# Windowed attention, MLP, channel mix, selective scan and a routed expert

A Trainium2 kernel in raw Bass, and a series of changes to it. Each change is traced through the code, then its result is given.

The kernel runs each sequence in groups of 512 positions through the stages head, front, middle, scan and back, and then a route and an expert stage per batch entry. Each engine has one generator per stage, and `run` steps all of them through the same list `order`. The tensor engine fills eight PSUM banks. The scalar and vector engines drain them, GpSimd does elementwise work in SBUF, and the sync engine issues the DMAs. Bank reuse is ordered by `filled` and `drained`, and most of the rest by counted semaphores whose targets `Sem.at` derives from `CREDIT`, the stage index and a per-stage count. In the middle stage a short convolution turns x into xc, and the scan stage streams rows of delta and u back from DRAM through rings of SBUF slots.

## The inputs

The reference program's inputs, by name, type and shape:

~~~text
L0_attn_x: float32 [8, 1024, 256]
L0_attn_w_qkv: float32 [768, 256]
L0_attn_w_o: float32 [256, 256]
L0_attn_ln1_g: float32 [256]
L0_attn_ln1_b: float32 [256]
L0_attn_ln2_g: float32 [256]
L0_attn_ln2_b: float32 [256]
L0_attn_mlp_w1: float32 [1024, 256]
L0_attn_mlp_b1: float32 [1024]
L0_attn_mlp_w2: float32 [256, 1024]
L0_attn_mlp_b2: float32 [256]
L0_ffn_W_r: float32 [256, 256]
L0_ffn_W_k: float32 [256, 256]
L0_ffn_W_v: float32 [256, 256]
L0_ffn_mu_r: float32 [256]
L0_ffn_mu_k: float32 [256]
L1_attn_in_proj_w: float32 [1024, 256]
L1_attn_conv_w: float32 [512, 1, 4]
L1_attn_x_proj_w: float32 [96, 512]
L1_attn_dt_proj_w: float32 [512, 64]
L1_attn_dt_proj_b: float32 [512]
L1_attn_A_log: float32 [512, 16]
L1_attn_D: float32 [512]
L1_attn_out_proj_w: float32 [256, 512]
L1_ffn_Wr: float32 [256, 8]
L1_ffn_br: float32 [8]
L1_ffn_W1: float32 [8, 256, 1024]
L1_ffn_b1: float32 [8, 1024]
L1_ffn_W2: float32 [8, 1024, 256]
L1_ffn_b2: float32 [8, 256]
~~~

## The kernel

This version passes the check below. Parts that the changes do not touch are left out, as marked.

~~~python
from contextlib import ExitStack
import concourse.bass as bass
from concourse import mybir
ALU = mybir.AluOpType
ACT = mybir.ActivationFunctionType
AX = mybir.AxisListType
F32 = mybir.dt.float32
BF16 = mybir.dt.bfloat16
U32 = mybir.dt.uint32
P = 128
CREDIT = 4
class Sem:
    def __init__(self, nc, ctx, name, per=1, step=1):
        self.sem = ctx.enter_context(nc.semaphore(name))
        self.per, self.step = per, step
    def at(self, i, k=1):
        return self.sem, (CREDIT + i * self.per + k) * self.step
class Use:
    def __init__(self, bank, n, f):
        self.bank, self.n, self.f = bank, n, f
ATT, LAG, RING = 2.2, 2, 4
QUAD = 4
AHEAD, SUM_AT, GATE_AT = 4, 3, 4
TILES = 64
VECTOR_TILE = 3
STEPS = {
    "head": [3] * 4,
    "front": [4] + [1] * 4 + [1.5] * 2 + [ATT] * (32 + LAG + 1)
    + [3, 3, 3, 4, 4, 4, 3.5, 3.5, 3, 4, 10, 2, 2, 3, 3, 3, 3],
    "middle": [1.7] * 8 + [3.4] * 4 + [4] + [1] * 4 + [4, 4],
    "scan": [1.5] * (TILES + GATE_AT),
    "back": [3.5, 3.5, 3, 3, 3],
    "route": [10],
    "expert": ([1.7] * 8 + [7] * 2) * 2,
}
ATT0 = 7
AFTER = ATT0 + 32 + LAG + 1
def uses_of(stage, step):
# ... lines 39 to 65 left out
        }.get(step - AFTER, [])
    if stage == "middle":
        if step < 4:
            return [(f"x{step}", (2, 3, 0, 1)[step])]
        if step < 8:
            return [(f"z{step - 4}", (6, 7, 2, 3)[step - 4])]
        if step < 12:
            return [(f"c{step - 8}", (0, 1, 6, 7)[step - 8])]
        if step == 12:
            return [("low", 2)]
        if step < 17:
            return [(f"dt{step - 13}", (3, 0, 1, 6)[step - 13])]
        return []
    if stage == "scan":
        out = [("c", 7), ("b", 7)] if step == 0 else []
        if step == 0:
            out += [("d0", 4), ("d1", 5)]
# ... lines 83 to 120 left out
def build_block_stack(nc, d):
    BATCH, SEQ, D = d["x"].shape
    KD = D // P
    GT = 4
    G = GT * P
    GROUPS = SEQ // G
    HEADS, HD = 16, 16
    WINDOW = 128
    FF = d["mlp_w1T"].shape[1]
    KF = FF // P
    ED = d["out_wT"].shape[0]
    KE = ED // P
    NS = d["A_log"].shape[1]
    RANK = d["dt_wT"].shape[0]
    TAPS = d["conv_w"].shape[1]
    EXPERTS, _, MFF = d["W1"].shape
    KM = MFF // P
    EPS = 1e-5
    MASKED = -1e30
    QSCALE = float(HD) ** -0.5
    PAIRS = HEADS // 2
    EL = P // NS
# ... lines 143 to 151 left out
    with ExitStack() as ctx:
        def sb(name, shape, dt=F32):
            return ctx.enter_context(nc.sbuf_tensor(name, shape, dt))
        banks = [ctx.enter_context(nc.psum_tensor(f"bank{i}", [P, 512], F32)) for i in range(8)]
        filled = [ctx.enter_context(nc.semaphore(f"filled{i}")) for i in range(8)]
        drained = [ctx.enter_context(nc.semaphore(f"drained{i}")) for i in range(8)]
        def free(u):
            return drained[u.bank], CREDIT + u.n
        def full(u):
            return filled[u.bank], CREDIT + u.f + 1
        def gone(u):
            return drained[u.bank], CREDIT + u.n + 1
# ... lines 164 to 172 left out
        w_dt = sb("w_dt", [RANK, ED])
        w_out = sb("w_out", [P, KE, D])
        w_route = sb("w_route", [P, KD, EXPERTS])
        b_route = sb("b_route", [1, EXPERTS])
        vecs = sb("vecs", [P, 64])
        conv_w = sb("conv_w", [P, KE, TAPS])
        conv_diag = sb("conv_diag", [P, KE, TAPS, P])
        a_rep = sb("a_rep", [P, TILES])
        pick_b = sb("pick_b", [RANK + 2 * NS, 2, NS, EL])
        own_row = sb("own_row", [P, EL])
        sum_n = sb("sum_n", [P, 4, 32])
        b2_rows = sb("b2_rows", [P, D])
        ident = sb("ident", [P, P])
# ... lines 186 to 211 left out
        TURNED = 6
# ... lines 213 to 220 left out
        xc = sb("xc", [P, KE, G])
        dbc = sb("dbc", [RANK + 2 * NS, G])
        delta = sb("delta", [P, KE, G])
        u = sb("u", [P, KE, G])
        state = sb("state", [P, TILES])
        region_s = sb("region_s", [P, 8 * G])
        xpT = region_s[:, 0:KE * (TAPS - 1 + G)].rearrange("p (e t) -> p e t", e=KE)
        d_rows = sb("d_rows", [P, 6, G])
        D_RING, U_RING = 6, 12
        b_rows = sb("b_rows", [P, G])
        c_rows = sb("c_rows", [P, G])
        x3 = sb("x3", [P, GROUPS, GT, D])
        y4T = sb("y4T", [P, KD, SEQ])
# ... lines 234 to 240 left out
        delta_dram = nc.dram_tensor("delta_dram", (2, ED, G), F32, kind="Internal").ap()
        u_dram = nc.dram_tensor("u_dram", (2, ED, G), F32, kind="Internal").ap()
        s_w = ctx.enter_context(nc.semaphore("weights_landed"))
        s_pool = ctx.enter_context(nc.semaphore("gpsimd_constants"))
        s_diag = ctx.enter_context(nc.semaphore("conv_diag_built"))
        s_a = ctx.enter_context(nc.semaphore("a_log_landed"))
        s_act = ctx.enter_context(nc.semaphore("a_rep_built"))
        s_chain = ctx.enter_context(nc.semaphore("constants_step"))
        s_dve = ctx.enter_context(nc.semaphore("vector_constants"))
        sems = []
        def sem(name, per=1, step=1):
            s = Sem(nc, ctx, name, per, step)
            sems.append(s)
            return s
# ... lines 255 to 261 left out
        out_stored = sem("out_stored", 2, 16)
        class Norm:
            def __init__(self, name, per):
                self.stats = sb(f"stats_{name}", [P, GT, 6])
                self.mean_var = sb(f"mean_var_{name}", [P, GT, 2])
                self.rstd = sb(f"rstd_{name}", [P, GT])
                self.stat = sem(f"ln_stat_{name}", 2 * per)
                self.power = sem(f"ln_rstd_{name}", 2 * per)
                self.out = sem(f"ln_out_{name}", per)
        ln_h, ln_f, ln_b = Norm("head", 2), Norm("front", 3), Norm("back", 1)
        carry_in = sem("carry_in")
        prob_ready = sem("prob_ready", 32)
        values_done = sem("values_done", 8)
        rden_ready = sem("rden_ready", 4)
# ... lines 276 to 278 left out
        base_ready = sem("base_ready")
        front_zero = sem("front_zero")
        diff_ready = sem("diff_ready")
        mix_ready = sem("mix_ready", 4)
        k_sq = sem("k_sq", 2)
        x2_ready = sem("x2_ready", 2)
        xp_ready = sem("xp_ready")
        tail_ready = sem("tail_ready")
        sp_in = sem("sp_in", 4)
        sp_exp = sem("sp_exp")
        sp_ln = sem("sp_ln", 4)
        u_ready = sem("u_ready", 4)
        bc_ready = sem("bc_ready")
        bx_ready = sem("bx_ready", TILES - TILES // 4)
# ... lines 293 to 303 left out
        def flat(ap):
            return ap.rearrange("p t c -> p (t c)")
        def tiles(t, n):
            return flat(t[:, 2 * n:2 * n + 2, :])
        def states_kept(i, k):
            return state_ready.sem, CREDIT + (i // 2) * TILES + (TILES if i % 2 else k)
        def landed(sems_of_slots, i, k):
            n = i * TILES + k
            s = sems_of_slots[n % len(sems_of_slots)]
            return s.sem, (CREDIT + n // len(sems_of_slots) + 1) * 16
        def rows_of(i, k):
            slot = (i * TILES + k) % U_RING
            return region_s[:, slot * G:(slot + 1) * G] if slot < 8 else u[:, slot - 8, :]
        def delta_of(i, k):
            return d_rows[:, (i * TILES + k) % D_RING, :]
        def place(k):
            m, j = divmod(k, 16)
            r, q = divmod(j, 4)
            return m, q, r
        def block_of(k):
            m, q, r = place(k)
            return 16 * m + 4 * q + r
        def bx_done(i, k):
            if k % 4 == VECTOR_TILE:
                return bx_own.at(i, k // 4 + 1)
            return bx_ready.at(i, k - k // 4 + 1)
        def turned(g, n):
            slot = n % TURNED
            if slot < 2:
                return probT[:, slot, :]
            if slot < 4:
                return x1[:, g, 2 * (slot - 2):2 * (slot - 2) + 2, :].rearrange("p t c -> p (t c)")
            return nT[:, slot - 4, 1:1 + G]
        def pe_transposes(e, src, u0, u1):
            for c, use in enumerate((u0, u1)):
                e.wait_ge(*free(use))
                for t in range(GT):
                    ins = e.transpose(banks[use.bank][:, t * P:(t + 1) * P], src[:, t, c * P:(c + 1) * P], ident[:, :])
                ins.then_inc(filled[use.bank], 1)
        def pe_product_T(e, use, lhsT, rhs, parts, rows=P):
            e.wait_ge(*free(use))
            for n in range(parts):
                ins = e.matmul(banks[use.bank][0:rows, :], lhsT(n), rhs(n), start=(n == 0), stop=(n == parts - 1))
            ins.then_inc(filled[use.bank], 1)
# ... lines 348 to 358 left out
        def pe_head(e, i):
            yield from range(4)
        def pe_front(e, i):
            g = i % GROUPS
            def use(name):
                return uses["front", i, name]
# ... lines 365 to 378 left out
            def turn(n):
                at = use(f"p{n}")
                e.wait_ge(*free(at))
                e.wait_ge(*prob_ready.at(i, n + 1))
                for par in range(2):
                    for half in range(2):
                        ins = e.transpose(banks[at.bank][:, (2 * par + half) * P:(2 * par + half + 1) * P],
                                          prob[:, n % RING, par, half * P:(half + 1) * P], ident[:, :])
                ins.then_inc(filled[at.bank], 1)
# ... lines 388 to 470 left out
            yield
            e.wait_ge(*ln_f.out.at(i, 3))
            pe_transposes(e, z, use("t4.0"), use("t4.1"))
            yield
        def pe_middle(e, i):
            def use(name):
                return uses["middle", i, name]
            e.wait_ge(*gone(uses["front", i, "t4.0"]))
            e.wait_ge(*gone(uses["front", i, "t4.1"]))
            for m in range(KE):
                pe_product_T(e, use(f"x{m}"), lambda n: w_in[:, n, m * P:(m + 1) * P], lambda n: nT[:, n, 1:1 + G], KD)
                yield
            for m in range(KE):
                pe_product_T(e, use(f"z{m}"), lambda n: w_in[:, n, ED + m * P:ED + (m + 1) * P],
                             lambda n: nT[:, n, 1:1 + G], KD)
                yield
            e.wait_ge(*xp_ready.at(i))
            for m in range(KE):
                e.wait_ge(*gone(use(f"x{m}")))
                pe_product_T(e, use(f"c{m}"), lambda n: conv_diag[:, m, n, :], lambda n: xpT[:, m, n:n + G], TAPS)
                yield
            for m in range(KE):
                e.wait_ge(*gone(use(f"c{m}")))
            pe_product_T(e, use("low"), lambda n: w_x[:, n, :], lambda n: xc[:, n, :], KE, rows=RANK + 2 * NS)
            yield
            e.wait_ge(*gone(use("low")))
            for m in range(KE):
                pe_product_T(e, use(f"dt{m}"), lambda n: w_dt[:, m * P:(m + 1) * P], lambda n: dbc[0:RANK, :], 1)
                yield
# ... lines 500 to 502 left out
            def use(name):
                return uses["scan", i, name]
            def rows_bc(name, j):
                at = use(name)
                e.wait_ge(*free(at))
                e.matmul(banks[at.bank][:, :], pick_b[:, j, :, :].rearrange("k n e -> k (n e)"), dbc[:, :],
                         start=True, stop=True).then_inc(filled[at.bank], 1)
# ... lines 510 to 527 left out
            def use(name):
                return uses["back", i, name]
# ... lines 530 to 538 left out
        def pe_route(e, b):
            at = uses["route", b, "pick"]
            e.wait_ge(*mean_ready.at(b))
            e.wait_ge(*free(at))
            for k in range(KD):
                e.matmul(banks[at.bank][0:1, 0:EXPERTS], mean[:, k:k + 1], w_route[:, k, :], start=(k == 0), stop=False)
            e.matmul(banks[at.bank][0:1, 0:EXPERTS], ones_row[:, 0:1], b_route[:, :],
                     start=False, stop=True).then_inc(filled[at.bank], 1)
            yield
        def pe_expert(e, b):
            e.wait_ge(*w_picked.at(b, 4))
            for g in range(GROUPS):
                e.wait_ge(*gone(uses["back", 2 * b + g, "t5.0"]))
                e.wait_ge(*gone(uses["back", 2 * b + g, "t5.1"]))
                for m in range(KM):
                    pe_product_T(e, uses["expert", b, f"e{g}.{m}"], lambda n: w_1[:, n, m * P:(m + 1) * P],
# ... lines 555 to 558 left out
                for n in range(GT // 2):
                    pe_product_rows(e, uses["expert", b, f"e{g}.{KM + n}"], n, lambda k, t: hT[:, k, t],
                                    lambda k: w_2[:, k, :], KM, bias=e_b2[:, :])
                    yield
        def act_transposed(e, pair, out, func=ACT.Copy, scale=None, bias=None):
            for c, use in enumerate(pair):
                e.wait_ge(*full(use))
                if bias is None:
                    ins = e.activation(out(c), banks[use.bank][:, :], func)
                else:
                    ins = e.activation(out(c), banks[use.bank][:, :], func, bias=bias[:, c:c + 1], scale=scale[:, c:c + 1])
                ins.then_inc(drained[use.bank], 1)
        def act_head(e, i):
            yield from range(4)
        def act_front(e, i):
            g = i % GROUPS
            def use(name):
                return uses["front", i, name]
            def norm_T(c):
                return nT[:, c, 1:1 + G]
            act_transposed(e, (use("t1.0"), use("t1.1")), norm_T, ACT.Identity, col["ln1_g"], col["ln1_b"])
            yield
            if i > 1:
                e.wait_ge(*gone(uses["back", i - 2, "w1"]))
            for m, name in enumerate(("q0", "q1")):
                at = use(name)
# ... lines 585 to 593 left out
            for n in range(32 + LAG + 1):
                if n > LAG and (n - LAG - 1) % PAIRS == PAIRS - 1:
# ... lines 596 to 598 left out
                    if c > 1:
                        e.wait_ge(*aT_ready.at(i, c - 1))
                    e.activation(ao[:, c % 2, :, :, :], banks[at.bank][:, :].rearrange("p (a k t) -> p a k t", a=2, k=KD),
                                 ACT.Copy).then_inc(drained[at.bank], 1)
                if LAG <= n < 32 + LAG:
                    at = use(f"p{n - LAG}")
                    e.wait_ge(*full(at))
                    if n - LAG >= TURNED:
                        e.wait_ge(*values_done.at(i, (n - LAG - TURNED) // QUAD + 1))
                    e.activation(turned(g, n - LAG), banks[at.bank][:, :], ACT.Copy).then_inc(drained[at.bank], 1)
                if n < 32:
                    c, p = divmod(n, PAIRS)
# ... lines 611 to 614 left out
                        ins = e.activation(tile, tile, ACT.Exp, scale=-1.0, bias=neg_max[:, c % 2, h:h + 1],
                                           accum_out=den[:, c % 2, h:h + 1])
                    ins.then_inc(prob_ready.sem, 1)
                yield
            yield
            yield
            yield
            act_transposed(e, (use("t2.0"), use("t2.1")), norm_T, ACT.Identity, col["ln2_g"], col["ln2_b"])
            yield
            for m in range(KF):
                at = use(f"h{m}")
                e.wait_ge(*full(at))
                e.activation(hT[:, m, :], banks[at.bank][:, :], ACT.Gelu,
                             bias=col["mlp_b1"][:, m:m + 1]).then_inc(drained[at.bank], 1)
                if m % 4 == 3:
                    yield
            yield
            yield
            yield
            yield
            e.wait_ge(*front_zero.at(i))
            act_transposed(e, (use("t3.0"), use("t3.1")), norm_T)
            yield
            for m in range(KD):
                at = use(f"rk{m}")
                e.wait_ge(*full(at))
                e.activation(aT[:, m, :], banks[at.bank][:, :], ACT.Relu).then_inc(drained[at.bank], 1)
            yield
            for n in range(GT // 2):
                at = use(f"rr{n}")
                e.wait_ge(*full(at))
                e.activation(tiles(z, n), banks[at.bank][:, :], ACT.Tanh, scale=0.5).then_inc(drained[at.bank], 1)
            yield
            yield
            yield
            yield
            act_transposed(e, (use("t4.0"), use("t4.1")), norm_T)
            yield
        def act_middle(e, i):
            def use(name):
                return uses["middle", i, name]
            yield from range(4)
            if i:
                e.wait_ge(*yg_ready.at(i - 1, KE))
            for m in range(KE):
                at = use(f"z{m}")
                e.wait_ge(*full(at))
                e.activation(zs[:, m, :], banks[at.bank][:, :], ACT.Silu).then_inc(drained[at.bank], 1)
                yield
            for m in range(KE):
                at = use(f"c{m}")
                e.wait_ge(*full(at))
                e.activation(xc[:, m, :], banks[at.bank][:, :], ACT.Silu).then_inc(drained[at.bank], 1)
                yield
            at = use("low")
            e.wait_ge(*full(at))
            e.activation(dbc[:, :], banks[at.bank][0:RANK + 2 * NS, :], ACT.Copy).then_inc(drained[at.bank], 1)
            yield
            yield from range(3)
            e.wait_ge(*sp_in.at(i, 4))
            e.activation(delta[:, :, :], delta[:, :, :], ACT.Exp).then_inc(sp_exp.sem, 1)
            e.wait_ge(*sp_exp.at(i))
            for m in range(KE):
                e.activation(delta[:, m, :], delta[:, m, :], ACT.Ln, bias=1.0).then_inc(sp_ln.sem, 1)
            yield
            yield
            yield
        def act_scan(e, i):
            def use(name):
                return uses["scan", i, name]
            def decays(k):
                at = use(f"d{k}")
                e.wait_ge(*landed(d_landed, i, k))
                e.wait_ge(*free(at))
                j = block_of(k)
                e.activation(banks[at.bank][:, :], delta_of(i, k), ACT.Exp,
                             scale=a_rep[:, j:j + 1]).then_inc(filled[at.bank], 1)
            def keep_state(k):
                if i % 2 == 0:
                    e.wait_ge(*gone(use(f"d{k}")))
                    e.activation(state[:, k:k + 1], rows_of(i, k)[:, G - 1:G], ACT.Copy).then_inc(state_ready.sem, 1)
            if i == 0:
                e.wait_ge(s_a, 16 * NS)
                e.activation(a_rep[:, :], a_rep[:, :], ACT.Exp).then_inc(s_act, 1)
                e.wait_ge(s_act, 1)
                e.activation(a_rep[:, :], a_rep[:, :], ACT.Copy, scale=-1.0).then_inc(s_act, 1)
                e.wait_ge(s_act, 2)
            for name, rows in (("c", c_rows), ("b", b_rows)):
# ... lines 703 to 706 left out
                ins = e.activation(rows[:, :], banks[at.bank][:, :], ACT.Copy)
                ins.then_inc(drained[at.bank] if name == "c" else bc_ready.sem, 1)
            decays(0)
            decays(1)
            for k in range(len(STEPS["scan"])):
                if k and k + 1 < TILES:
                    decays(k + 1)
                if 0 < k <= TILES:
                    keep_state(k - 1)
                yield
        def act_back(e, i):
            g = i % GROUPS
            yield from range(4)
            if i > 1:
                e.wait_ge(*mean_sum.at(i // 2 - 1))
            for c in range(KD):
                at = uses["back", i, f"t5.{c}"]
                e.wait_ge(*full(at))
                e.activation(y4T[:, c, g * G:(g + 1) * G], banks[at.bank][:, :], ACT.Copy,
                             accum_out=sums[:, g, c:c + 1]).then_inc(drained[at.bank], 1)
            yield
        def act_route(e, b):
            yield
        def act_expert(e, b):
            e.wait_ge(*w_picked.at(b, 4))
            for g in range(GROUPS):
                for m in range(KM):
                    at = uses["expert", b, f"e{g}.{m}"]
                    e.wait_ge(*full(at))
                    e.activation(hT[:, m, :], banks[at.bank][:, :], ACT.Relu,
                                 bias=e_b1[:, m:m + 1]).then_inc(drained[at.bank], 1)
                    yield
                yield
                yield
        def dve_stats(e, ln, i, k, src):
            for t in range(GT):
                ins = e.bn_stats(ln.stats[:, t, :], src[:, t, :])
            ins.then_inc(ln.stat.sem, 1)
            e.wait_ge(*ln.stat.at(i, 2 * k + 1))
            for t in range(GT):
                ins = e.bn_aggr(ln.mean_var[:, t, :], ln.stats[:, t, :])
            ins.then_inc(ln.stat.sem, 1)
        def dve_apply(e, ln, i, k, src, dst):
            e.wait_ge(*ln.power.at(i, 2 * k + 2))
            for t in range(GT):
                ins = e.tensor_scalar(dst[:, t, :], src[:, t, :], ln.mean_var[:, t, 0:1], ln.rstd[:, t:t + 1],
                                      ALU.subtract, ALU.mult)
            ins.then_inc(ln.out.sem, 1)
        def dve_head(e, i):
            e.wait_ge(*x_landed.at(i))
            dve_stats(e, ln_h, i, 0, x_in)
            yield
            if i:
                e.wait_ge(*base_sum.at(i - 1))
            dve_apply(e, ln_h, i, 0, x_in, y)
            yield
            e.wait_ge(*ln_h.out.at(i, 1))
            dve_stats(e, ln_h, i, 1, y)
            yield
            if i:
                e.wait_ge(*full(uses["front", i - 1, "t4.1"]))
            if i > 1:
                e.wait_ge(*full(uses["back", i - 2, "t5.1"]))
            dve_apply(e, ln_h, i, 1, y, z)
            yield
        def dve_front(e, i):
            g = i % GROUPS
            def use(name):
                return uses["front", i, name]
            yield
# ... lines 777 to 815 left out
            for n in range(GT // 2):
                at = use(f"o{n}")
                e.wait_ge(*full(at))
                e.tensor_tensor(tiles(y, n), banks[at.bank][:, :], tiles(y, n), ALU.add).then_inc(drained[at.bank], 1)
            yield
            e.wait_ge(*gone(use("o0")))
            e.wait_ge(*gone(use("o1")))
            dve_stats(e, ln_f, i, 0, y)
            yield
            e.wait_ge(*aT_ready.at(i, 4))
            dve_apply(e, ln_f, i, 0, y, z)
            yield
            yield
            yield
            yield
            for n in range(GT // 2):
                at = use(f"m{n}")
                e.wait_ge(*full(at))
                e.wait_ge(*base_ready.at(i))
                xs = tiles(x1[:, g, :, :], n)
                e.tensor_tensor(xs, banks[at.bank][:, :], xs, ALU.add).then_inc(drained[at.bank], 1)
                yield
            e.wait_ge(*gone(use("m0")))
            e.wait_ge(*gone(use("m1")))
            dve_stats(e, ln_f, i, 1, x1[:, g, :, :])
            yield
            dve_apply(e, ln_f, i, 1, x1[:, g, :, :], z)
            if g == 0:
                ins = e.memset(nT[:, :, 0:1], 0.0)
            else:
                ins = e.tensor_copy(nT[:, :, 0:1], last_n[:, :, :])
            ins.then_inc(front_zero.sem, 1)
            yield
# ... lines 849 to 851 left out
            for a, mu in ((1, "mu_k"), (0, "mu_r")):
                for k in range(KD):
                    e.scalar_tensor_tensor(out=mixT[:, a, k, :], in0=diff[:, k, :], scalar=col[mu][:, k:k + 1],
                                           in1=nT[:, k, 0:G], op0=ALU.mult, op1=ALU.add).then_inc(mix_ready.sem, 1)
            yield
            yield
            yield
            for n in range(GT // 2):
# ... lines 860 to 862 left out
                e.scalar_tensor_tensor(out=tiles(z, n), in0=tiles(z, n), scalar=1.0, in1=banks[at.bank][:, :],
                                       op0=ALU.add, op1=ALU.mult).then_inc(drained[at.bank], 1)
            for n in range(GT // 2):
                xs = tiles(x1[:, g, :, :], n)
                e.wait_ge(*gone(use(f"rv{n}")))
                e.scalar_tensor_tensor(out=xs, in0=tiles(z, n), scalar=0.5, in1=xs,
                                       op0=ALU.mult, op1=ALU.add).then_inc(x2_ready.sem, 1)
            yield
            e.wait_ge(*x2_ready.at(i, 2))
            dve_stats(e, ln_f, i, 2, x1[:, g, :, :])
            yield
            dve_apply(e, ln_f, i, 2, x1[:, g, :, :], z)
            yield
            yield
        def dve_middle(e, i):
            g = i % GROUPS
            def use(name):
                return uses["middle", i, name]
            if i:
                e.wait_ge(*summed.at(i - 1, TILES // 4))
            if g == 0:
                ins = e.memset(xpT[:, :, 0:TAPS - 1], 0.0)
            else:
                e.wait_ge(*tail_ready.at(i // 2))
                ins = e.tensor_copy(xpT[:, :, 0:TAPS - 1], xp_tail[:, :, :])
            ins.then_inc(xp_ready.sem, 1)
            for m in range(KE):
                at = use(f"x{m}")
                e.wait_ge(*full(at))
                e.tensor_copy(xpT[:, m, TAPS - 1:TAPS - 1 + G], banks[at.bank][:, :]).then_inc(drained[at.bank], 1)
                yield
            yield from range(9)
            for m in range(KE):
                at = use(f"dt{m}")
                e.wait_ge(*full(at))
                if i:
                    e.wait_ge(*full(uses["back", i - 1, "w1"]))
                e.tensor_scalar(delta[:, m, :], banks[at.bank][:, :], col["dt_b"][:, m:m + 1], 40.0,
                                ALU.add, ALU.min).then_inc(sp_in.sem, 1)
                yield
            yield
            for m in range(KE):
                at = use(f"dt{m}")
                e.wait_ge(*sp_ln.at(i, m + 1))
                e.scalar_tensor_tensor(out=delta[:, m, :], in0=banks[at.bank][:, :], scalar=col["dt_b"][:, m:m + 1],
                                       in1=delta[:, m, :], op0=ALU.add, op1=ALU.max).then_inc(drained[at.bank], 1)
            for m in range(KE):
                e.wait_ge(*gone(use(f"dt{m}")))
                e.tensor_tensor(u[:, m, :], delta[:, m, :], xc[:, m, :], ALU.mult).then_inc(u_ready.sem, 1)
            yield
        def dve_scan(e, i):
            def use(name):
                return uses["scan", i, name]
            def times_b(k):
                at, rows = use("b"), rows_of(i, k)
                e.wait_ge(*full(at))
                e.wait_ge(*landed(u_landed, i, k))
                ins = e.tensor_tensor(rows, rows, banks[at.bank][:, :], ALU.mult)
                ins.then_inc(bx_own.sem, 1)
                if k + 4 >= TILES:
                    e.wait_ge(*bx_own.at(i, TILES // 4))
                    e.wait_ge(*bc_ready.at(i))
                    e.sem_inc(drained[at.bank], 1)
            def run_h(k):
                at, rows = use(f"d{k}"), rows_of(i, k)
                e.wait_ge(*full(at))
                e.wait_ge(*bx_done(i, k))
                if i % 2:
                    e.wait_ge(*states_kept(i - 1, k + 1))
                e.tensor_tensor_scan(rows, banks[at.bank][:, :], rows, state[:, k:k + 1] if i % 2 else 0.0,
                                     ALU.mult, ALU.add).then_inc(drained[at.bank], 1)
            def gate(m):
                at = use(f"y{m}")
                e.wait_ge(*summed.at(i, 4 * m + 4))
                e.scalar_tensor_tensor(out=xc[:, m, :], in0=xc[:, m, :], scalar=col["D"][:, m:m + 1],
                                       in1=banks[at.bank][:, :], op0=ALU.mult, op1=ALU.add).then_inc(drained[at.bank], 1)
                e.wait_ge(*gone(at))
                e.wait_ge(*d_stored[m].at(i))
                e.tensor_tensor(delta[:, m, :], xc[:, m, :], zs[:, m, :], ALU.mult).then_inc(yg_ready.sem, 1)
            for k in range(len(STEPS["scan"])):
                if k + 1 < TILES and (k + 1) % 4 == VECTOR_TILE:
# ... lines 944 to 949 left out
        def dve_back(e, i):
# ... lines 951 to 953 left out
            for n in range(GT // 2):
                at = uses["back", i, f"w{n}"]
                e.wait_ge(*full(at))
                e.tensor_tensor(tiles(x3[:, g, :, :], n), banks[at.bank][:, :], tiles(x1[:, g, :, :], n),
                                ALU.add).then_inc(drained[at.bank], 1)
                yield
            e.wait_ge(*gone(uses["back", i, "w0"]))
            e.wait_ge(*gone(uses["back", i, "w1"]))
            dve_stats(e, ln_b, i, 0, x3[:, g, :, :])
            yield
            e.wait_ge(*full(uses["front", min(i + 1, 2 * BATCH - 1), "t4.1"]))
            dve_apply(e, ln_b, i, 0, x3[:, g, :, :], z)
            yield
            yield
        def dve_route(e, b):
            at = uses["route", b, "pick"]
            for g in range(GROUPS):
                for c in range(KD):
                    e.wait_ge(*gone(uses["back", 2 * b + g, f"t5.{c}"]))
            e.tensor_tensor(mean[:, :], sums[:, 0, :], sums[:, 1, :], ALU.add).then_inc(mean_sum.sem, 1)
            e.wait_ge(*mean_sum.at(b))
            e.tensor_scalar(mean[:, :], mean[:, :], 1.0 / SEQ, None, ALU.mult).then_inc(mean_ready.sem, 1)
            e.wait_ge(*full(at))
            e.tensor_copy(scores[:, :], banks[at.bank][0:1, 0:EXPERTS]).then_inc(drained[at.bank], 1)
            e.wait_ge(*gone(at))
            e.max(top[:, :], scores[:, :]).then_inc(max_ready.sem, 1)
            e.wait_ge(*max_ready.at(b))
            if b:
                e.wait_ge(*w_picked.at(b - 1, 4))
            e.max_index(top_i[:, :], top[:, :], scores[:, :]).then_inc(pick_ready.sem, 1)
            yield
        def dve_expert(e, b):
            for g in range(GROUPS):
                yield from range(KM)
                for n in range(GT // 2):
                    at = uses["expert", b, f"e{g}.{KM + n}"]
                    xs = tiles(x3[:, g, :, :], n)
                    e.wait_ge(*full(at))
                    e.tensor_tensor(xs, banks[at.bank][:, :], xs, ALU.add).then_inc(drained[at.bank], 1)
                    yield
        def pool_rstd(e, ln, i, k):
            e.wait_ge(*ln.stat.at(i, 2 * k + 2))
            e.wait_ge(*ln.out.at(i, k))
            e.tensor_scalar(ln.rstd[:, :], ln.mean_var[:, :, 1], EPS, None, ALU.add).then_inc(ln.power.sem, 1)
            e.wait_ge(*ln.power.at(i, 2 * k + 1))
            e.tensor_tensor(ln.rstd[:, :], ln.rstd[:, :], power[:, :], ALU.pow).then_inc(ln.power.sem, 1)
        def pool_head(e, i):
            pool_rstd(e, ln_h, i, 0)
            yield
            yield
            pool_rstd(e, ln_h, i, 1)
            yield
            yield
        def pool_front(e, i):
            g = i % GROUPS
            def use(name):
                return uses["front", i, name]
# ... lines 1011 to 1019 left out
            for n in range(32 + LAG + 1):
                if n > LAG and (n - LAG - 1) % PAIRS == PAIRS - 1:
                    c = (n - LAG - 1) // PAIRS
                    e.wait_ge(*gone(use(f"a{c}")))
                    e.tensor_tensor(aT[:, :, c * P:(c + 1) * P], ao[:, c % 2, 0, :, :], ao[:, c % 2, 1, :, :],
                                    ALU.mult).then_inc(aT_ready.sem, 1)
                if n and n % PAIRS == 0 and n <= 32:
                    c = n // PAIRS - 1
# ... lines 1028 to 1036 left out
            yield
            e.tensor_tensor(x1[:, g, :, :], x_in[:, :, :], y[:, :, :], ALU.add).then_inc(base_sum.sem, 1)
            e.wait_ge(*base_sum.at(i))
            e.tensor_tensor(x1[:, g, :, :], x1[:, g, :, :],
                            b2_rows[:, :].rearrange("p (o c) -> p o c", o=1).broadcast_to([P, GT, D]),
                            ALU.add).then_inc(base_ready.sem, 1)
            yield from range(6)
            pool_rstd(e, ln_f, i, 1)
# ... lines 1045 to 1047 left out
            e.wait_ge(*gone(use("t3.1")))
            e.tensor_tensor(diff, nT[:, :, 1:1 + G], nT[:, :, 0:G], ALU.subtract).then_inc(diff_ready.sem, 1)
            yield
            for m in range(KD):
                e.wait_ge(*gone(use(f"rk{m}")))
                e.tensor_tensor(aT[:, m, :], aT[:, m, :], aT[:, m, :], ALU.mult).then_inc(k_sq.sem, 1)
            yield
            yield
            yield
            pool_rstd(e, ln_f, i, 2)
            yield
            yield
            yield
        def pool_middle(e, i):
            yield from range(11)
            if i % 2 == 0:
                for m in range(KE):
                    e.wait_ge(*gone(uses["middle", i, f"x{m}"]))
                e.tensor_copy(xp_tail[:, :, :], xpT[:, :, G:G + TAPS - 1]).then_inc(tail_ready.sem, 1)
            yield from range(8)
        def pool_scan(e, i):
            def times_b(k):
                if k % 4 != VECTOR_TILE:
                    rows = rows_of(i, k)
                    e.wait_ge(*landed(u_landed, i, k))
                    e.tensor_tensor(rows, rows, b_rows[:, :], ALU.mult).then_inc(bx_ready.sem, 1)
            def times_c(k):
                rows = rows_of(i, k)
                e.wait_ge(*gone(uses["scan", i, f"d{k}"]))
                if i % 2 == 0:
                    e.wait_ge(*states_kept(i, k + 1))
                e.tensor_tensor(rows, rows, c_rows[:, :], ALU.mult).then_inc(hc_ready.sem, 1)
            e.wait_ge(*bc_ready.at(i))
            times_b(0)
            times_b(1)
            for k in range(len(STEPS["scan"])):
                if k + 2 < TILES:
                    times_b(k + 2)
                if 0 < k <= TILES:
                    times_c(k - 1)
                yield
        def pool_back(e, i):
            yield
            yield
            pool_rstd(e, ln_b, i, 0)
            yield
            yield
            yield
        def pool_route(e, b):
            yield
        def pool_expert(e, b):
            yield from range(20)
        def sp_head(e, i):
            yield from range(4)
        def sp_front(e, i):
            yield from range(AFTER + 2)
            if i + 1 < 2 * BATCH:
                e.wait_ge(*base_sum.at(i))
                e.dma_start(x_in[:, :, :], x_view[i + 1]).then_inc(x_landed.sem, 16)
            yield from range(15)
        def sp_middle(e, i):
            yield from range(18)
            for m in range(KE):
                e.wait_ge(*gone(uses["middle", i, f"dt{m}"]))
                e.dma_start(delta_dram[i % 2, m * P:(m + 1) * P, :], delta[:, m, :]).then_inc(d_stored[m].sem, 16)
            for m in range(KE):
                e.wait_ge(*u_ready.at(i, m + 1))
                e.dma_start(u_dram[i % 2, m * P:(m + 1) * P, :], u[:, m, :]).then_inc(u_stored[m].sem, 16)
            yield
        def sp_scan(e, i):
            def load(k):
# ... lines 1119 to 1123 left out
                e.dma_start(delta_of(i, k), delta_dram[i % 2, rows, :].rearrange(
                    "(o e) t -> o e t", o=1).broadcast_to([NS, EL, G])).then_inc(
                        d_landed[(i * TILES + k) % D_RING].sem, 16)
                if k == 0:
                    for n in range(KE):
                        e.wait_ge(*u_stored[n].at(i))
                    if i % 2 == 0:
                        e.wait_ge(*tail_ready.at(i // 2))
                if k >= U_RING:
                    e.wait_ge(*summed.at(i, (k - U_RING) // 4 + 1))
                e.dma_start(rows_of(i, k), u_dram[i % 2, rows, :].rearrange(
                    "(o e) t -> o e t", o=1).broadcast_to([NS, EL, G])).then_inc(
                        u_landed[(i * TILES + k) % U_RING].sem, 16)
            for k in range(AHEAD):
# ... lines 1138 to 1142 left out
        def sp_back(e, i):
            yield from range(5)
        def sp_route(e, b):
            e.wait_ge(*pick_ready.at(b))
            pick = e.value_load(top_i[0:1, 0:1], min_val=0, max_val=EXPERTS - 1)
            e.wait_ge(*full(uses["front", min(2 * b + 2, 2 * BATCH - 1), "t4.1"]))
            if b:
                e.wait_ge(*gone(uses["expert", b - 1, f"e1.{KM + 1}"]))
# ... lines 1151 to 1157 left out
        def sp_expert(e, b):
            for g in range(GROUPS):
                yield from range(KM + 1)
                for n in range(GT // 2):
                    e.wait_ge(*gone(uses["expert", b, f"e{g}.{KM + n}"]))
                e.dma_start(out_view[2 * b + g], x3[:, g, :, :]).then_inc(out_stored.sem, 16)
                if g and b < BATCH - 1:
                    for dst, src in MLP_WEIGHTS:
                        e.dma_start(dst, src).then_inc(w_back.sem, 16)
                yield
        MLP_WEIGHTS = (
# ... lines 1169 to 1171 left out
        WEIGHTS = (
# ... lines 1173 to 1187 left out
        def run(e, head, front, middle, scan, back, route, expert):
            stages = {"head": head, "front": front, "middle": middle, "scan": scan, "back": back,
                      "route": route, "expert": expert}
            begun = {}
            for stage, i, step in order:
                if (stage, i) not in begun:
                    begun[stage, i] = stages[stage](e, i)
                next(begun[stage, i])
            for (stage, i), rest in begun.items():
                assert next(rest, "end") == "end", (stage, i)
        def constants(e):
            e.wait_ge(s_w, 16 * len(WEIGHTS))
            e.wait_ge(s_pool, 1)
            e.wait_ge(s_dve, 3)
            e.wait_ge(s_diag, 3)
# ... lines 1203 to 1241 left out
        def _(e):
# ... lines 1243 to 1249 left out
            e.wait_ge(s_dve, 2)
            for q in range(4):
                ins = e.memset(col["own"][32 * q:32 * q + 16, 1:2], 0.0)
            ins.then_inc(s_dve, 1)
            e.wait_ge(s_w, 16 * len(WEIGHTS))
            e.wait_ge(s_pool, 1)
            for m in range(KE):
                for k in range(TAPS):
                    ins = e.tensor_scalar(conv_diag[:, m, k, :], ident[:, :], conv_w[:, m, k:k + 1], None, ALU.mult)
            for j in range(2):
                at = RANK + j * NS
                e.tensor_copy(pick_b[:, j, :, :], ident[0:RANK + 2 * NS, at:at + NS].rearrange(
                    "k (n o) -> k n o", o=1).broadcast_to([RANK + 2 * NS, NS, EL]))
            e.memset(sum_n[:, :, :], 0.0).then_inc(s_diag, 1)
            e.tensor_reduce(own_row[:, :], ident[:, :].rearrange("p (n e) -> p e n", e=EL), AX.X, ALU.add).then_inc(s_diag, 1)
            e.wait_ge(s_diag, 2)
            for r in range(4):
# ... lines 1267 to 1271 left out
        def _(e):
            constants(e)
            run(e, act_head, act_front, act_middle, act_scan, act_back, act_route, act_expert)
        @block.tensor
        def _(e):
            constants(e)
            run(e, pe_head, pe_front, pe_middle, pe_scan, pe_back, pe_route, pe_expert)
def kernel(**inputs):
# ... lines 1280 to 1283 left out
    def columns(v):
        return np.ascontiguousarray(v.reshape(-1, P).T)
    def transposed(v):
        return np.ascontiguousarray(v.T)
# ... lines 1288 to 1308 left out
    d = {n: nc.dram_tensor(f"in_{n}", v.shape, mybir.dt.from_np(v.dtype), kind="ExternalInput").ap()
         for n, v in arrays.items()}
    x = arrays["x"]
    d["out"] = nc.dram_tensor("out_y", x.shape, mybir.dt.from_np(x.dtype), kind="ExternalOutput").ap()
# ... lines 1313 to 1316 left out
~~~

## The check

Each version is built for the chip and then run in the instruction-level simulator with its race detector on. The run must end, and the outputs must be finite and agree with the reference within bounds. A version can fail by a data race (a PSUM bank conflict among them), a semaphore race, a deadlock, NaN or inf, wrong values, a read of memory that it has not written, or a refusal by the build. The simulator fills memory that was never written with NaN and refuses most reads of bytes that still belong to an earlier tile.

## Change 1, to the kernel above

~~~diff
--- before.py
+++ after.py
@@ -27,7 +27,7 @@
     "head": [3] * 4,
     "front": [4] + [1] * 4 + [1.5] * 2 + [ATT] * (32 + LAG + 1)
     + [3, 3, 3, 4, 4, 4, 3.5, 3.5, 3, 4, 10, 2, 2, 3, 3, 3, 3],
-    "middle": [1.7] * 8 + [3.4] * 4 + [4] + [1] * 4 + [4, 4],
+    "middle": [3] * 4 + [1.7] * 4 + [1] * 4 + [4] + [1] * 4 + [4, 4],
     "scan": [1.5] * (TILES + GATE_AT),
     "back": [3.5, 3.5, 3, 3, 3],
     "route": [10],
@@ -69,11 +69,9 @@
             return [(f"x{step}", (2, 3, 0, 1)[step])]
         if step < 8:
             return [(f"z{step - 4}", (6, 7, 2, 3)[step - 4])]
-        if step < 12:
-            return [(f"c{step - 8}", (0, 1, 6, 7)[step - 8])]
         if step == 12:
             return [("low", 2)]
-        if step < 17:
+        if 12 < step < 17:
             return [(f"dt{step - 13}", (3, 0, 1, 6)[step - 13])]
         return []
     if stage == "scan":
@@ -282,8 +280,11 @@
         mix_ready = sem("mix_ready", 4)
         k_sq = sem("k_sq", 2)
         x2_ready = sem("x2_ready", 2)
-        xp_ready = sem("xp_ready")
-        tail_ready = sem("tail_ready")
+        tap_first = sem("tap_first", KE)
+        taps = sem("taps", 2 * KE)
+        edge = sem("edge", 3 * KE)
+        xc_ready = sem("xc_ready", KE)
+        tail_ready = sem("tail_ready", KE)
         sp_in = sem("sp_in", 4)
         sp_exp = sem("sp_exp")
         sp_ln = sem("sp_ln", 4)
@@ -484,13 +485,9 @@
                 pe_product_T(e, use(f"z{m}"), lambda n: w_in[:, n, ED + m * P:ED + (m + 1) * P],
                              lambda n: nT[:, n, 1:1 + G], KD)
                 yield
-            e.wait_ge(*xp_ready.at(i))
+            yield from range(4)
             for m in range(KE):
-                e.wait_ge(*gone(use(f"x{m}")))
-                pe_product_T(e, use(f"c{m}"), lambda n: conv_diag[:, m, n, :], lambda n: xpT[:, m, n:n + G], TAPS)
-                yield
-            for m in range(KE):
-                e.wait_ge(*gone(use(f"c{m}")))
+                e.wait_ge(*xc_ready.at(i, m + 1))
             pe_product_T(e, use("low"), lambda n: w_x[:, n, :], lambda n: xc[:, n, :], KE, rows=RANK + 2 * NS)
             yield
             e.wait_ge(*gone(use("low")))
@@ -653,18 +650,24 @@
         def act_middle(e, i):
             def use(name):
                 return uses["middle", i, name]
-            yield from range(4)
             if i:
                 e.wait_ge(*yg_ready.at(i - 1, KE))
             for m in range(KE):
+                at = use(f"x{m}")
+                e.wait_ge(*full(at))
+                e.activation(xc[:, m, :], banks[at.bank][:, :], ACT.Copy,
+                             scale=conv_w[:, m, TAPS - 1:TAPS]).then_inc(tap_first.sem, 1)
+                yield
+            for m in range(KE):
                 at = use(f"z{m}")
                 e.wait_ge(*full(at))
                 e.activation(zs[:, m, :], banks[at.bank][:, :], ACT.Silu).then_inc(drained[at.bank], 1)
                 yield
             for m in range(KE):
-                at = use(f"c{m}")
-                e.wait_ge(*full(at))
-                e.activation(xc[:, m, :], banks[at.bank][:, :], ACT.Silu).then_inc(drained[at.bank], 1)
+                e.wait_ge(*gone(use(f"x{m}")))
+                if i % 2:
+                    e.wait_ge(*edge.at(i // 2, 3 * m + 3))
+                e.activation(xc[:, m, :], xc[:, m, :], ACT.Silu).then_inc(xc_ready.sem, 1)
                 yield
             at = use("low")
             e.wait_ge(*full(at))
@@ -880,16 +883,27 @@
                 return uses["middle", i, name]
             if i:
                 e.wait_ge(*summed.at(i - 1, TILES // 4))
-            if g == 0:
-                ins = e.memset(xpT[:, :, 0:TAPS - 1], 0.0)
-            else:
-                e.wait_ge(*tail_ready.at(i // 2))
-                ins = e.tensor_copy(xpT[:, :, 0:TAPS - 1], xp_tail[:, :, :])
-            ins.then_inc(xp_ready.sem, 1)
             for m in range(KE):
                 at = use(f"x{m}")
                 e.wait_ge(*full(at))
-                e.tensor_copy(xpT[:, m, TAPS - 1:TAPS - 1 + G], banks[at.bank][:, :]).then_inc(drained[at.bank], 1)
+                e.wait_ge(*tap_first.at(i, m + 1))
+                if g == 0:
+                    e.tensor_copy(xp_tail[:, m, :], banks[at.bank][:, G - TAPS + 1:G]).then_inc(tail_ready.sem, 1)
+                else:
+                    e.wait_ge(*tail_ready.at(i // 2, KE))
+                for n in range(1, TAPS):
+                    tap = conv_w[:, m, TAPS - 1 - n:TAPS - n]
+                    if g:
+                        e.scalar_tensor_tensor(out=xc[:, m, 0:n], in0=xp_tail[:, m, TAPS - 1 - n:TAPS - 1], scalar=tap,
+                                               in1=xc[:, m, 0:n], op0=ALU.mult, op1=ALU.add).then_inc(edge.sem, 1)
+                    ins = e.scalar_tensor_tensor(out=xc[:, m, n:G], in0=banks[at.bank][:, 0:G - n], scalar=tap,
+                                                 in1=xc[:, m, n:G], op0=ALU.mult, op1=ALU.add)
+                    if n < TAPS - 1:
+                        ins.then_inc(taps.sem, 1)
+                        e.wait_ge(*taps.at(i, 2 * m + n))
+                        if g:
+                            e.wait_ge(*edge.at(i // 2, 3 * m + n))
+                ins.then_inc(drained[at.bank], 1)
                 yield
             yield from range(9)
             for m in range(KE):
@@ -1060,10 +1074,6 @@
             yield
         def pool_middle(e, i):
             yield from range(11)
-            if i % 2 == 0:
-                for m in range(KE):
-                    e.wait_ge(*gone(uses["middle", i, f"x{m}"]))
-                e.tensor_copy(xp_tail[:, :, :], xpT[:, :, G:G + TAPS - 1]).then_inc(tail_ready.sem, 1)
             yield from range(8)
         def pool_scan(e, i):
             def times_b(k):
@@ -1127,8 +1137,6 @@
                 if k == 0:
                     for n in range(KE):
                         e.wait_ge(*u_stored[n].at(i))
-                    if i % 2 == 0:
-                        e.wait_ge(*tail_ready.at(i // 2))
                 if k >= U_RING:
                     e.wait_ge(*summed.at(i, (k - U_RING) // 4 + 1))
                 e.dma_start(rows_of(i, k), u_dram[i % 2, rows, :].rearrange(
@@ -1253,9 +1261,6 @@
             ins.then_inc(s_dve, 1)
             e.wait_ge(s_w, 16 * len(WEIGHTS))
             e.wait_ge(s_pool, 1)
-            for m in range(KE):
-                for k in range(TAPS):
-                    ins = e.tensor_scalar(conv_diag[:, m, k, :], ident[:, :], conv_w[:, m, k:k + 1], None, ALU.mult)
             for j in range(2):
                 at = RANK + j * NS
                 e.tensor_copy(pick_b[:, j, :, :], ident[0:RANK + 2 * NS, at:at + NS].rearrange(
~~~

The change takes the convolution off the tensor engine: the scalar engine writes one tap of each x bank into xc, the vector engine adds the other taps, and Silu runs in place. Two things are to be checked: whether every update of xc follows the one it builds on through tap_first, taps and edge, and whether xp_tail carries each even group's last columns to the odd group before any overwrite.

`act_middle` writes `xc[:, m, :]` from bank x{m} and raises tap_first, KE per stage. `dve_middle` waits for `tap_first.at(i, m + 1)` before adding. The additions n = 1 and 2 over columns n to G raise taps, 2 * KE per stage, and `taps.at(i, 2 * m + n)` precedes the next n. In odd groups the edge addition covers the disjoint columns 0 to n, raises edge three times per m and is waited for at 3 * m + n. The third addition raises drained. Silu waits for `gone(use(f"x{m}"))` and, in odd groups, `edge.at(i // 2, 3 * m + 3)`. Within a stage tap_first, taps and edge have one raising engine each, and bank reuse is ordered by `filled` and `drained`, so every update follows the one it reads.

An even group copies `G - TAPS + 1:G` of each bank into xp_tail and raises tail_ready KE times. The odd group waits for `tail_ready.at(i // 2, KE)`. The next overwrite is on the vector engine behind its `sp_ln` waits, and the scalar engine raises sp_ln only after Silu's edge waits. The odd group's reads are finished by then.

Verdict: it passes the check.

Result: the version passed the check.

## Change 2, on top of change 1

~~~diff
--- before.py
+++ after.py
@@ -174,7 +174,6 @@
         b_route = sb("b_route", [1, EXPERTS])
         vecs = sb("vecs", [P, 64])
         conv_w = sb("conv_w", [P, KE, TAPS])
-        conv_diag = sb("conv_diag", [P, KE, TAPS, P])
         a_rep = sb("a_rep", [P, TILES])
         pick_b = sb("pick_b", [RANK + 2 * NS, 2, NS, EL])
         own_row = sb("own_row", [P, EL])
@@ -222,7 +221,6 @@
         u = sb("u", [P, KE, G])
         state = sb("state", [P, TILES])
         region_s = sb("region_s", [P, 8 * G])
-        xpT = region_s[:, 0:KE * (TAPS - 1 + G)].rearrange("p (e t) -> p e t", e=KE)
         d_rows = sb("d_rows", [P, 6, G])
         D_RING, U_RING = 6, 12
         b_rows = sb("b_rows", [P, G])
~~~

The change deletes the SBUF tensor conv_diag and the view xpT of region_s. Two things are to be checked: whether no remaining instruction or constant set-up refers to conv_diag or xpT, and whether the buffers allocated after conv_diag, region_s among them, keep their sizes and valid contents at their new addresses.

conv_diag had a writer, the `tensor_scalar` loop of the vector set-up, and a reader, the products into the c banks. xpT was touched by those products, by `dve_middle`'s edge fill and bank copies, and by the pool's tail copy. In the version it starts from, `pe_middle` waits for xc_ready instead, `dve_middle` reads `banks[at.bank]` and xp_tail, `pool_middle` only yields, and the set-up goes from `e.wait_ge(s_pool, 1)` to pick_b. The printed s_diag increments sit on the `sum_n` memset and the `own_row` reduction, not on the deleted loop. Both names have lost their users.

xpT was a slice and allocated nothing, so region_s stays `[P, 8 * G]`, 16 KiB per partition with G = 512. conv_diag held KE * TAPS * P fp32 values per partition, a multiple of 512 bytes, and removing it lowers the SBUF demand. Later tensors keep their declared shapes, and operands are slices of named tensors, so they follow the new addresses. A slot from `rows_of` ends at or before 8 * G or lies in u, and its DMA is awaited through `landed` before it is read.

Verdict: it passes the check.

Result: the version passed the check.

## Change 3, on top of change 2

~~~diff
--- before.py
+++ after.py
@@ -654,7 +654,7 @@
                 at = use(f"x{m}")
                 e.wait_ge(*full(at))
                 e.activation(xc[:, m, :], banks[at.bank][:, :], ACT.Copy,
-                             scale=conv_w[:, m, TAPS - 1:TAPS]).then_inc(tap_first.sem, 1)
+                             scale=conv_w[:, m, TAPS - 1:TAPS]).then_inc(taps.sem, 1)
                 yield
             for m in range(KE):
                 at = use(f"z{m}")
@@ -884,7 +884,7 @@
             for m in range(KE):
                 at = use(f"x{m}")
                 e.wait_ge(*full(at))
-                e.wait_ge(*tap_first.at(i, m + 1))
+                e.wait_ge(*taps.at(i, 3 * m + 1))
                 if g == 0:
                     e.tensor_copy(xp_tail[:, m, :], banks[at.bank][:, G - TAPS + 1:G]).then_inc(tail_ready.sem, 1)
                 else:
@@ -898,7 +898,7 @@
                                                  in1=xc[:, m, n:G], op0=ALU.mult, op1=ALU.add)
                     if n < TAPS - 1:
                         ins.then_inc(taps.sem, 1)
-                        e.wait_ge(*taps.at(i, 2 * m + n))
+                        e.wait_ge(*taps.at(i, 3 * m + n + 1))
                         if g:
                             e.wait_ge(*edge.at(i // 2, 3 * m + n))
                 ins.then_inc(drained[at.bank], 1)
~~~

The change has the scalar engine's first-tap activation increment taps instead of tap_first, and renumbers the vector engine's waits on taps to three per m. Two things are to be checked: whether the per-stage count declared for taps equals the increments that arrive in a stage, and whether each value waited for on taps proves that the particular write to xc has finished, with two engines incrementing it.

taps is declared as `sem("taps", 2 * KE)`. A stage now brings KE increments from the scalar engine and 2 * KE from the vector engine, 12 against 8 with KE at 4. From i = 1 the targets lie four too low per stage. That is a real fault, but for i = 0 the term `i * self.per` is zero, so the first stage breaks on the second place before it matters.

In stage 0 the first activation brings the count to CREDIT + 1, and the vector engine starts on m = 0. Its n = 1 addition raises taps, and it then waits for `taps.at(i, 3 * m + n + 1)`, CREDIT + 2. The scalar engine's activation for x1 raises the same semaphore after only `full` of x1, a bank of its own. Nothing holds it behind the vector engine's addition or its wait. If it lands first, CREDIT + 2 is reached while the n = 1 addition still runs.

The n = 2 addition then reads `xc[:, m, n:G]` unfinished. The Trainium skill's page "VectorE: DVE Perf Modes" says back-to-back operations on this engine do not order a read after a write. The value does not identify its writer.

Verdict: it fails with a semaphore race.

Result: the version failed with a semaphore race.

~~~text
SemaphoreRace: Activation (I-20536) increments semaphore 176:taps from 7 to 8 and is not ordered after DVE (I-10112)'s wait for it >= 6, which can be met by DVE (I-10110) (incremented it to 6) and also by this update: on hardware the wait may pass after either.
~~~
